# Decoder layer: biased attention, gated retention, top-6 mixture of experts

A Trainium2 kernel in raw Bass, and a series of changes to it. Each change is traced through the code, then its result is given.

The kernel processes 4096 rows as 32 tiles of 128, and in phases such as attention every engine gets a list of stages with lags: in step s the helper `tiles` runs a stage of lag l on tile s - l, in the order of the list. In the attention phase the tensor engine projects `xt[u]`, forms scores, transposes probabilities and multiplies them with the values, while the scalar and vector engines evacuate PSUM, apply the softmax and normalise. Later phases mix with the context, route rows to experts and add the expert results. Buffers indexed by `u` alternate between tiles, and only semaphores order the engines: `ev(name, t)` awaits t + 7 increments (times the increments per tile), of which the first six come from `credit`. Loads of `xt[u]` are counted on `xt_ld0` and `xt_ld1`, 16 per load.

## The inputs

The reference program's inputs, by name, type and shape:

~~~text
x: float32 [64, 64, 256]
ctx_2048: float32 [64, 64, 256]
L0_attn_qkv_w: float32 [768, 256]
L0_attn_qkv_b: float32 [768]
L0_attn_out_w: float32 [256, 256]
L0_attn_out_b: float32 [256]
L0_attn_alibi_slopes: float32 [16]
L0_xattn_Wh: float32 [2, 128, 128]
L0_xattn_wg_w: float32 [256, 256]
L0_xattn_wo_w: float32 [256, 256]
L0_xattn_gn_gamma: float32 [256]
L0_xattn_gn_beta: float32 [256]
L0_ffn_gate_w: float32 [64, 256]
L0_ffn_experts_w1: float32 [64, 176, 256]
L0_ffn_experts_w2: float32 [64, 256, 176]
L0_ffn_shared_gate_up: float32 [704, 256]
L0_ffn_shared_down: float32 [256, 352]
~~~

## The kernel

This version passes the check below. Parts that the changes do not touch are left out, as marked.

~~~python
from contextlib import ExitStack
import math
import numpy as np
import concourse.bass as bass
from concourse import mybir
F32 = mybir.dt.float32
BF16 = mybir.dt.bfloat16
I32 = mybir.dt.int32
U32 = mybir.dt.uint32
ACT = mybir.ActivationFunctionType
ALU = mybir.AluOpType
AX = mybir.AxisListType.X
P = 128
B, S, D = 64, 64, 256
T = B * S
NT = T // P
H, HD = 16, 16
VD = HD + 1
RH = 2
E, I, K = 64, 176, 6
IC = I // 2
SH = 2 * I
SC = 3
SE = (0, P, SH - P)
BLOCKS = T * K // P + E
FILL = 4
BW = BLOCKS + 8
WS1, WS2 = 4, 8
ROW = D + 2 * K
NOWHERE = 1 << 20
SPARE = BLOCKS - 1
HUGE = 3e38
CHOSEN = 1 << 16
ORD = NT + 1
ORDER = [8 * m + 2 * g + par for g in range(4) for m in range(2) for par in range(2)]
LN_EPS, GN_EPS = 1e-5, 1e-3
PAGE = ("need", "start", "filled", "beyond", "taken", "base", "place", "moved", "kept", "top")
PER_TILE = {"pt_ready": 2, "pt_evac": 2, "w1_copied": 4, "w2_copied": 4, "h_ready": 2, "gu_ready": 2, "uplace_done": 2, "page_steps": len(PAGE)}
IM = 128
IR = I - IM
IQ = 64
W1 = 2 * (IM + IQ)
UW = W1 + 2 * D
QUAD_CREDIT = {"ux_evac": 4, "silu_done": 5, "y_evac": 6}
CREDIT = 6
def decoder_layer(nc, a, out):
    listd = nc.dram_tensor("expert_rows", ((BLOCKS + 1) * P, ROW), F32, kind="Internal").ap()
    yd = nc.dram_tensor("expert_results", (T * K, D), F32, kind="Internal").ap()
    with ExitStack() as ctx:
        def sb(name, shape, dt=F32):
            return ctx.enter_context(nc.sbuf_tensor(name, shape, dt))
        sems = {}
        def sem(name):
            if name not in sems:
                sems[name] = ctx.enter_context(nc.semaphore(name))
            return sems[name]
        def ev(name, t):
            n = PER_TILE.get(name, 1)
            return sem(name), (t + 1 + CREDIT) * n
        def paged(step, t):
            return sem("page_steps"), (t + CREDIT) * len(PAGE) + PAGE.index(step) + 1
        def clipped(name, t):
            return ev(name, min(t, NT - 1) if isinstance(t, int) else t)
        def half(name, t, h):
            return sem(name), (t + CREDIT) * 2 + h + 1
        def credit(eng, *names):
            for name in names:
                eng.sem_inc(sem(name), QUAD_CREDIT.get(name, CREDIT) * PER_TILE.get(name, 1))
        def drain(lags, ways, since, until=None):
            deep = -(-max(l for l, _ in lags) // ways) * ways
            for s in range(NT + since, NT + (deep if until is None else until)):
                for l, f in lags:
                    if 0 <= s - l < NT:
                        f((s - l) // ways, (s - l) % ways)
        def tiles(eng, lags, ways=2, until=None):
            deep = -(-max(l for l, _ in lags) // ways) * ways
            for s in range(deep):
                for l, f in lags:
                    if s - l >= 0:
                        f((s - l) // ways, (s - l) % ways)
            with eng.Fori(0, (NT - deep) // ways) as i:
                for r in range(ways):
                    for l, f in lags:
                        f(i + (deep + r - l) // ways, (r - l) % ways)
            drain(lags, ways, 0, until)
        def but_last(f):
            def stage(k, u):
                if not (isinstance(k, int) and 2 * k + u == NT - 1):
                    f(k, u)
            return stage
        def expert_of(group, v):
            return (group & (E - 1)) + ((group >> (4 + 2 * v)) & 3) if v else group & (E - 1)
        def quad(name, q):
            return sem(name), q + 1 + QUAD_CREDIT[name]
# ... lines 95 to 97 left out
            def words_of(q):
                return [eng.value_load(table[0:1, bass.ds(q * per + v, 1)], min_val=0, max_val=top - 1) for v in range(per)]
# ... lines 100 to 126 left out
                    def load_ahead(s):
                        for l in ahead:
                            for n in range(s * per, (s + 1) * per):
                                eng.reg_load(ahead[l][n], table[0:1, bass.ds(i * (2 * per) + (deep - l + 2) * per + n, 1)])
# ... lines 131 to 136 left out
        def const(name, src, shape, dt=F32):
            consts[name] = (sb("c_" + name, shape, dt), src)
            return consts[name][0]
# ... lines 140 to 264 left out
        def carve(count, n):
            i = x_used[0]
            x_used[0] += count * n
            return arena[:, i:i + count * n].rearrange("p (b n) -> p b n", b=count)
# ... lines 269 to 284 left out
        psum = ctx.enter_context(nc.psum_tensor("psum", [P, 8, 512], F32))
        def bank(i, n=2):
            return psum[:, i, 0:n * P].rearrange("p (c n) -> p c n", c=n)
# ... lines 288 to 307 left out
        def rows(t):
            return bass.ds(t * P, P)
        def slot(buf, t):
            names = "bcd"[:len(buf.shape) - 2]
            spaced = " ".join(names)
            return buf[:, bass.ds(t, 1)].rearrange(f"p a {spaced} -> p (a {names[0]}) {' '.join(names[1:])}")
        def load(eng, dst, src, name):
            eng.dma_start(dst, src).then_inc(sem(name), 16)
        def ld(name, k, u, n=1):
            return sem(f"{name}{u}"), 16 * n * (k + 1)
        def stored(name, k, u):
            return sem(f"{name}{u}"), 16 * (k + 1)
        def prime(eng, *names):
            for name in names:
                n = primed[0]
                primed[0] += 1
                eng.dma_start(junk[0:1, n:n + 1], a["ident"][0:1, n:n + 1]).then_inc(sem(name), 16)
        def two(stage):
            return lambda k, u: stage(2 * k + u // 2, u % 2)
# ... lines 327 to 332 left out
        def load_consts(eng, name, wanted):
            for c in wanted:
                eng.dma_start(consts[c][0][:], consts[c][1]).then_inc(sem(name), 16)
        def settle(eng):
            eng.sem_inc(sem("waits_passed"), 1)
        @block.sync
        def _(sp):
            load_consts(sp, "qkv_consts", qkv_consts[0:1])
            for t in range(2):
                load(sp, xt[t][:], a["x_t"][:, t * P:(t + 1) * P].rearrange("(c p) n -> p c n", p=P), f"xt_ld{t}")
            load_consts(sp, "first_consts", first_consts)
            sp.wait_ge(sem("zeroed"), 4)
            def load_a(k, u):
                t = 2 * k + u
                sp.wait_ge(*ev("xnb_done", t - 2))
                load(sp, xn[u][:], a["x"][rows(2 * k + u), :], f"xn_ld{u}")
# ... lines 349 to 355 left out
            def load_b(k, u):
                t = 2 * k + u
                sp.wait_ge(*ev("a_added", t - 2))
                load(sp, cbt[u][:], a["ctx_t"][:, bass.ds(t * P, P)].rearrange("(c p) n -> p c n", p=P), f"cbt_ld{u}")
            tiles(sp, [(0, load_a), (0, fill), (6, load_b)])
            def load_c(k, u):
                t = 4 * k + u
                sp.wait_ge(*ev("zw_ready", t - 4))
                load(sp, cn[u], a["ctx"][rows(t), :], f"cn_ld{u}")
            sp.wait_ge(*ev("s_ready", NT - 1))
            tiles(sp, [(0, load_c)], ways=4)
            prime(sp, "out_st0", "out_st1", "out_st2", "out_st3")
            sp.wait_ge(*ev("zw_ready", NT - 1))
            def load_up(e, i):
                sp.dma_start(ring1[:, i, :], a["w_experts"][bass.ds(e, 1), :, 0:W1].rearrange("a p n -> (a p) n"))\
                  .then_inc(sem("w1_ld"), 16)
            def load_down(e, i):
                sp.dma_start(ring2[:, i, :], a["w_experts"][bass.ds(e, 1), :, W1:UW].rearrange("a p n -> (a p) n"))\
                  .then_inc(sem("w2_ld"), 16)
# ... lines 375 to 389 left out
            for e in range(WS1, WS2 - 1):
                when_free(e, WS1, "w1_ld", "w1_copied")
                load_up(e, e % WS1)
            with sp.Fori(0, (E - WS2) // WS2) as k:
                for i in range(WS2):
                    e = WS2 * k + i + WS2 - 1
                    when_free(e, WS1, "w1_ld", "w1_copied")
                    load_up(e, (i + WS2 - 1) % WS1)
                    when_free(e + 1, WS2, "w2_ld", "w2_copied")
                    load_down(e + 1, i)
            when_free(E - 1, WS1, "w1_ld", "w1_copied")
            load_up(E - 1, (E - 1) % WS1)
            units = sp.value_load(units_n[0:1, 0:1], min_val=T * K // P // 8, max_val=BLOCKS // 8)
            for u in range(2):
                sp.wait_ge(sem(f"y_out{u}"), units * 64 + 16)
                settle(sp)
            def load_e(k, u):
                t = 4 * k + u
                sp.wait_ge(*ev("ln3_sum", t - 4))
                load(sp, y6[u].rearrange("p k n -> p (k n)"),
                     yd.rearrange("(t k) n -> t (k n)", k=K)[rows(t), :], f"y6_ld{u}")
            tiles(sp, [(0, load_e)], ways=4)
        @block.tensor
        def _(pe):
            credit(pe, "qk_ready", "v_ready", "s_ready", "pt_ready", "o_ready", "ot_ready", "r_ready",
                   "xbt_ready", "mxt_ready", "a_added", "zw_ready", "co_ready", "ct_ready",
                   "cr_ready", "x2t_ready", "lg_ready", "gu_ready", "rank_ready", "sd_ready",
                   "ux_ready", "h_ready", "y_ready")
            pe.wait_ge(sem("qkv_consts"), n_qkv)
            def project_v(k, u):
                t = 2 * k + u
                pe.wait_ge(*ev("v_evac", t - 1))
                pe.wait_ge(*ev("ot_evac", t - 3))
                if isinstance(t, int) and t == 1:
                    pe.wait_ge(sem("first_consts"), n_first)
                    for h in range(RH):
                        m = pe.matmul(ps_ot[:, h, :], wht[:, h, :], wht[:, h, :], start=True, stop=True)
                    m.then_inc(sem("m2_ready"), 1)
                for b in range(2):
                    for c in range(2):
                        for par in range(2):
                            col = 2 * D + par * P
                            q = pe.matmul(ps_v[par * S:(par + 1) * S, b, :], xt[u][:, c, b * S:(b + 1) * S],
                                          wqkv[:, c, col:col + P], start=c == 0, stop=c == 1)
                q.then_inc(sem("v_ready"), 1)
            def project_qk(k, u):
                t = 2 * k + u
                pe.wait_ge(*ld("xt_ld", k, u))
                pe.wait_ge(*ev("q_evac", t - 1))
                for m in range(2):
                    for ps, first_col in ((ps_q, 0), (ps_k, D)):
                        for c in range(2):
                            col = first_col + m * P
                            q = pe.matmul(ps[m], wqkv[:, c, col:col + P], xt[u][:, c, :],
                                          start=c == 0, stop=c == 1)
                q.then_inc(sem("qk_ready"), 1)
            def prob_transpose(h):
                def stage(k, u):
                    t = 2 * k + u
                    if h == 0:
                        pe.wait_ge(*ev("exp_done", t))
                    pe.wait_ge(*half("pt_evac", t + h - 1, 1 - h))
                    for g in range(4):
                        g2 = 4 * h + g
                        q = pe.transpose(ps_pt[:, g, :], prob[u][:, 2 * g2:2 * g2 + 2, :]
                                         .rearrange("p a s -> p (a s)"), ident[:])
                    q.then_inc(sem("pt_ready"), 1)
                return stage
            def out_project(k, u):
                t = 2 * k + u
                pe.wait_ge(*ev("ot_evac", t))
                pe.wait_ge(*clipped("s_read", t + 2))
                pe.wait_ge(*ev("ln1_sum", t - 1))
                for c in range(2):
                    q = pe.matmul(ps_r, ot[u][:, c, :], wout[:, c, :], start=c == 0, stop=c == 1)
                q.then_inc(sem("r_ready"), 1)
            def scores(k, u):
                t = 2 * k + u
                pe.wait_ge(*ev("q_evac", t))
                pe.wait_ge(*ev("s_read", t - 1))
                pe.wait_ge(*ev("xbt_evac", t - 5))
                pe.wait_ge(*ev("mxt_evac", t - 6))
                if not isinstance(t, int) or t > 6:
                    pe.wait_ge(*ev("a_kept", t - 7))
# ... lines 474 to 480 left out
                q.then_inc(sem("s_ready"), 1)
            def out_transpose(k, u):
                t = 2 * k + u
                pe.wait_ge(*ev("o_norm", t))
                pe.wait_ge(*clipped("v_evac", t + 2))
                for c in range(2):
                    q = pe.transpose(ps_ot[:, c, :], on[u][:, c * P:(c + 1) * P], ident[:])
                q.then_inc(sem("ot_ready"), 1)
            def attend(k, u):
                t = 2 * k + u
                pe.wait_ge(*ev("pt_evac", t))
                pe.wait_ge(*ev("v_evac", t))
                pe.wait_ge(*ev("o_norm", t - 1))
                for g in range(8):
                    for b in range(2):
                        q = pe.matmul(ps_o[b * S:(b + 1) * S, 2 * VD * g:2 * VD * (g + 1)],
                                      pt[u][:, g, b * S:(b + 1) * S], vbd[u][:, b, 2 * VD * g:2 * VD * (g + 1)],
                                      start=True, stop=True)
                q.then_inc(sem("o_ready"), 1)
            def b_transpose(k, u):
                t = 2 * k + u
                pe.wait_ge(*ev("ln1_done", t))
                pe.wait_ge(*clipped("s_read", t + 4))
                pe.wait_ge(*ev("xbt_evac", t - 1))
                for c in range(2):
                    q = pe.transpose(ps_bt[:, c, :], xb[u][:, c * P:(c + 1) * P], ident[:])
                q.then_inc(sem("xbt_ready"), 1)
            def b_mix(k, u):
                t = 2 * k + u
                pe.wait_ge(*ev("xbt_evac", t))
                pe.wait_ge(*ev("mxt_evac", t - 1))
                if isinstance(t, int) and t == 0:
                    pe.wait_ge(sem("m2_done"), 1)
                for h in range(RH):
                    q = pe.matmul(ps_bm[:, h, :], m2[:, h, :], slot(xtall, t)[:, h, :], start=True, stop=True)
                q.then_inc(sem("mxt_ready"), 1)
            def b_scores(k, u):
                t = 2 * k + u
                pe.wait_ge(*ev("mxt_evac", t))
                pe.wait_ge(*ld("cbt_ld", k, u))
                pe.wait_ge(*clipped("s_read", t + 6))
                pe.wait_ge(*ev("a_kept", t - 1))
                for h in range(RH):
                    for b in range(2):
                        own = slice(b * S, (b + 1) * S)
                        q = pe.matmul(ps_a[own, h, :], cbt[u][:, h, own], mxt[u][:, h, own], start=True, stop=True)
                q.then_inc(sem("a_added"), 1)
            tiles(pe, [(1, project_v), (8, b_scores), (6, b_transpose), (7, b_mix), (2, prob_transpose(0)), (4, out_project),
                       (1, scores), (2, prob_transpose(1)), (3, out_transpose), (0, project_qk), (2, attend)])
            pe.wait_ge(*ev("ln1_sum", NT - 1))
            pe.wait_ge(sem("late_consts"), n_late)
            pe.wait_ge(*ev("a_kept", NT - 1))
            for h in range(RH):
                q = pe.matmul(ps_ad[:, h, :], pair[:], adiag[:, h, :], start=True, stop=True)
            q.then_inc(sem("ad_ready"), 1)
            pe.wait_ge(sem("abd_done"), 2)
            def c_z_gate(k, u):
                t = 4 * k + u
                pe.wait_ge(*ld("cn_ld", k, u))
                pe.wait_ge(*ev("w_evac", t - 1))
                for h in range(RH):
                    q = pe.matmul(ps_z[:, h, :], cn[u][:, h * P:(h + 1) * P], abd[:, h, :], start=True, stop=True)
                for m in range(2):
                    for c in range(2):
                        q = pe.matmul(ps_w[:, m, :], wg[:, c, m * P:(m + 1) * P], slot(xtall, t)[:, c, :],
                                      start=c == 0, stop=c == 1)
                q.then_inc(sem("zw_ready"), 1)
            def c_out(k, u):
                t = 2 * k + u
                pe.wait_ge(*ev("z_evac", t))
                pe.wait_ge(*ev("gn_done", t - 1))
                for h in range(RH):
                    q = pe.matmul(ps_co[:, h * P:(h + 1) * P], zt[u][:, h, :], wh[:, h, :], start=True, stop=True)
                q.then_inc(sem("co_ready"), 1)
            def c_transpose(k, u):
                t = 2 * k + u
                pe.wait_ge(*ev("gn_done", t))
                pe.wait_ge(*ev("yt_done", t - 1))
                for c in range(2):
                    q = pe.transpose(ps_ct[:, c, :], ln["gn", u][5][:, c * P:(c + 1) * P], ident[:])
# ... lines 561 to 604 left out
            def shared_down(k, u):
# ... lines 606 to 611 left out
                q.then_inc(sem("sd_ready"), 1)
            tiles(pe, [(0, c_z_gate), (4, two(ranks)), (2, two(c_project)), (3, x2_transpose), (0, two(c_out)),
                       (1, two(c_transpose)), (3, two(router)), (4, two(but_last(shared_up(0)))), (5, two(shared_down)),
                       (4, two(but_last(shared_up(1))))], 4, until=4)
# ... lines 616 to 658 left out
                m.then_inc(sem("h_ready"), 1)
                for v in range(4):
                    for c in range(2):
                        m = pe.matmul(ps_hm[:, v * P:(v + 1) * P], uw[:, 4 * u + v, c * (IM + IQ):c * (IM + IQ) + IM],
                                      uxt[:, 8 * u + 2 * v + c, :], start=c == 0, stop=c == 1)
                m.then_inc(sem("h_ready"), 1)
            def b_x_t(k, u):
                q = 2 * k + u
                pe.wait_ge(sem(f"ur_ld{u}"), 64 * (k + 1))
                pe.wait_ge(*quad("ux_evac", q - 1))
                for v in range(4):
                    for c in range(2):
                        m = pe.transpose(ps_ux[:, v // 2, (2 * (v % 2) + c) * P:(2 * (v % 2) + c + 1) * P],
                                         ur[:, 4 * u + v, c * P:(c + 1) * P], ident[:])
                m.then_inc(sem("ux_ready"), 1)
            quads(pe, [(1, b_x_t), (4, b_down), (2, b_up)])
        @block.scalar
        def _(act):
            load_consts(act, "qkv_consts", qkv_consts[1:])
            load_consts(act, "bias_consts", bias_consts)
            act.preload_act_table(ACT.Exp)
            credit(act, "v_evac", "ln1_done", "gn_done", "ln2_done", "ln3_done", "q_evac", "exp_done", "pt_evac", "ot_evac", "xbt_evac", "z_evac", "w_evac", "yt_done",
                   "x2t_evac", "lg_evac", "ntop_done", "wexp_done", "tope_done", "th_done",
                   "silu_done", "y_evac")
            act.wait_ge(sem("qkv_consts"), n_qkv)
            act.activation(bqs[:], bqk[:, 0:2], ACT.Copy, scale=float(HD) ** -0.5).then_inc(sem("bqs_done"), 1)
            act.wait_ge(sem("bqs_done"), 1)
            act.wait_ge(sem("vbd_zeroed"), 6)
            def load_xt(k, u):
                t = 2 * k + u
                if not isinstance(t, int) or t >= 2:
                    act.wait_ge(*ev("v_ready", t - 2))
                    load(act, xt[u][:], a["x_t"][:, bass.ds(t * P, P)].rearrange("(c p) n -> p c n", p=P), f"xt_ld{u}")
            def norm_apply(name, t, u, src, dst=None):
                act.wait_ge(*ev(name + "_rstd", t))
                _, _, _, _, rs, y = ln[name, u]
                act.activation(y[:] if dst is None else dst, src, ACT.Identity, bias=shift[name, u][1][:],
                               scale=rs[:]).then_inc(sem(name + "_done"), 1)
            def apply1(k, u):
                act.wait_ge(*ev("xb_kept", 2 * k + u - 2))
                act.wait_ge(*ev("xbt_ready", 2 * k + u - 2))
                norm_apply("ln1", 2 * k + u, u, ln["ln1", u][0][:], xb[u][:])
            def q_evac(k, u):
                t = 2 * k + u
                act.wait_ge(*ev("k_evac", t))
                act.wait_ge(*ev("s_ready", t - 2))
                for m in range(2):
                    q = act.activation(qt[u][:, m, :], ps_q[m], ACT.Identity, bias=bqs[:, m:m + 1], scale=float(HD) ** -0.5)
                q.then_inc(sem("q_evac"), 1)
            def exps(k, u):
                t = 2 * k + u
                act.wait_ge(*ev("centred", t))
                act.activation(prob[u][:], prob[u][:], ACT.Exp).then_inc(sem("exp_done"), 1)
            def pt_evac(h):
                def stage(k, u):
                    t = 2 * k + u
                    if h == 0:
                        act.wait_ge(*ev("o_ready", t - 2))
                    act.wait_ge(*half("pt_ready", t, h))
                    act.activation(pt[u][:, 4 * h:4 * h + 4, :], ps_pt, ACT.Copy).then_inc(sem("pt_evac"), 1)
                return stage
            def v_evac(k, u):
                t = 2 * k + u
                act.wait_ge(*ev("v_ready", t))
                act.wait_ge(*ev("o_ready", t - 2))
                if isinstance(t, int) and t == 1:
                    act.wait_ge(sem("first_consts"), n_first)
                    act.wait_ge(sem("m2_ready"), 1)
                    act.activation(m2[:], ps_ot, ACT.Copy).then_inc(sem("m2_done"), 1)
                for par in range(2):
                    own = slice(par * S, (par + 1) * S)
                    q = act.activation(vbd[u][own].rearrange("p b (g a d) -> p b g a d", a=2, d=VD)[:, :, :, par, 0:HD],
                                       ps_v[own].rearrange("p b (g d) -> p b g d", d=HD), ACT.Copy)
                q.then_inc(sem("v_evac"), 1)
            def ot_evac(k, u):
                t = 2 * k + u
                act.wait_ge(*ev("ot_ready", t))
                act.wait_ge(*ev("r_ready", t - 2))
                for c in range(2):
                    q = act.activation(ot[u][:, c, :], ps_ot[:, c, :], ACT.Identity, bias=bv[:, c:c + 1])
                q.then_inc(sem("ot_evac"), 1)
            def xbt_evac(k, u):
                t = 2 * k + u
                act.wait_ge(*ev("xbt_ready", t))
                act.activation(slot(xtall, t), ps_bt, ACT.Copy).then_inc(sem("xbt_evac"), 1)
            tiles(act, [(3, exps), (2, v_evac), (2, q_evac), (7, xbt_evac), (3, pt_evac(0)), (0, load_xt), (6, apply1),
                        (3, pt_evac(1)), (4, ot_evac)])
            act.wait_ge(sem("late_consts"), n_late)
            def z_evac(k, u):
                t = 2 * k + u
                act.wait_ge(*ev("zw_ready", t))
                act.wait_ge(*ev("co_ready", t - 2))
                act.activation(zt[u][:], ps_z, ACT.Copy).then_inc(sem("z_evac"), 1)
            def w_evac(k, u):
                t = 2 * k + u
                act.wait_ge(*ev("zw_ready", t))
                act.wait_ge(*ev("gt_done", t - 2))
                act.activation(wt[u][:], ps_w, ACT.Relu).then_inc(sem("w_evac"), 1)
            def group_apply(k, u):
                t = 2 * k + u
                act.wait_ge(*ev("ct_ready", t - 2))
                act.wait_ge(*ev("pair_done", t))
                act.activation(ln["gn", u][5][:], ps_co, ACT.Identity, bias=pair_sh[u][:, 0:1],
                               scale=pair_rs[u][:, 0:1]).then_inc(sem("gn_done"), 1)
            def apply2(k, u):
                t = 4 * k + u
                act.wait_ge(*ev("scattered", t - 4))
                act.wait_ge(*ev("xsh_done", t - 4))
                act.activation(row[u][:, D + K:ROW], slot(places, t), ACT.Copy)
                act.wait_ge(*ev("pair_done", t + 2))
                own = u % 2
                act.activation(row[u][:, 0:D], ln["ln2", u % 2][0][:], ACT.Identity, bias=pair_sh[own][:, 1:2],
                               scale=pair_rs[own][:, 1:2]).then_inc(sem("ln2_done"), 1)
            def scale_shift(k, u):
                t = 2 * k + u
                act.wait_ge(*ev("ct_ready", t))
                act.wait_ge(*ev("gt_done", t - 2))
# ... lines 776 to 779 left out
            def x2t_evac(k, u):
                t = 2 * k + u
                act.wait_ge(*ev("x2t_ready", t))
                act.wait_ge(*ev("gu_ready", t - 2))
                act.activation(x2t[u][:], ps_x2t, ACT.Copy).then_inc(sem("x2t_evac"), 1)
            def lg_evac(k, u):
                t = 2 * k + u
                act.wait_ge(*ev("lg_ready", t))
                act.wait_ge(*ev("rest_done", t - 2))
                act.activation(lg[u][:, 0:E], ps_lg, ACT.Copy).then_inc(sem("lg_evac"), 1)
            def top6_negative(k, u):
                t = 2 * k + u
                act.wait_ge(*ev("top_done", t))
                act.wait_ge(*ev("wexp_done", t - 2))
                act.activation(ntop[u][:], top[u][:, 0:1], ACT.Copy, scale=-1.0).then_inc(sem("ntop_done"), 1)
# ... lines 795 to 799 left out
            def top6_float(k, u):
                t = 4 * k + u
                act.wait_ge(*ev("topi_done", t))
                act.activation(row[u][:, D:D + K], topi[u % 2][:, 0:K], ACT.Copy).then_inc(sem("tope_done"), 1)
            def th_g(k, u):
                t = 2 * k + u
                act.wait_ge(*half("gu_ready", t, 0))
                act.wait_ge(*ev("sg_done", t - 2))
                act.activation(th[u], ps_g, ACT.Tanh, scale=0.5).then_inc(sem("th_done"), 1)
            tiles(act, [(3, apply2), (0, two(z_evac)), (1, two(group_apply)), (4, two(top6_negative)), (3, two(x2t_evac)),
                        (4, top6_float), (0, two(w_evac)), (1, two(scale_shift)), (3, two(lg_evac)), (4, two(th_g)),
                        (4, two(w_exp))], ways=4)
# ... lines 812 to 838 left out
            def apply3(k, u):
                act.wait_ge(*stored("out_st", k, u))
                norm_apply("ln3", 4 * k + u, u, ln["ln3", u][0][:])
            def store_e(k, u):
                t = 4 * k + u
                act.wait_ge(*ev("ln3_done", t))
                act.dma_start(out[rows(t), :], ln["ln3", u][5][:]).then_inc(sem(f"out_st{u}"), 16)
            tiles(act, [(0, apply3), (0, store_e)], ways=4)
            for u in range(4):
                act.wait_ge(sem(f"out_st{u}"), 16 * (NT // 4 + 1))
        @block.gpsimd
        def _(pool):
# ... lines 851 to 874 left out
            def add_bias(k, u):
                t = 2 * k + u
                pool.wait_ge(*ld("xn_ld", k, u))
                pool.wait_ge(*ev("ln1_sum", t - 2))
                pool.tensor_tensor(xnb[u][:], xn[u][:], bout[:], ALU.add).then_inc(sem("xnb_done"), 1)
            tiles(pool, [(0, add_bias), (2, rstd("ln1", 0))])
            pool.wait_ge(sem("filled"), 16 * 2 * NT)
            def pair_rstd(t, u):
# ... lines 883 to 888 left out
            def pair(k, u):
                pair_rstd(4 * k + u, u % 2)
# ... lines 891 to 901 left out
            def scatter_end(k, u):
                pool.wait_ge(sem(f"scatter{u}"), 16 * K * (k + 1))
                pool.sem_inc(sem("scattered"), 1)
            tiles(pool, [(1, pair), (5, scatter), (6, scatter_end)], ways=4)
            pool.wait_ge(sem("tables"), 1)
            def scatter_result(k, u):
# ... lines 908 to 915 left out
            pool.drain()
            tiles(pool, [(0, rstd("ln3", 0, 4))], ways=4)
        @block.vector
        def _(dve):
# ... lines 920 to 929 left out
            dve.memset(sdn[0:32, 2, :], 0.0).then_inc(sem("zeroed"), 1)
            credit(dve, "k_evac", "s_read", "max_done", "centred", "rinv_done", "o_norm", "ln1_sum",
                   "ln1_stat", "ln1_mv", "mxt_evac", "gn_stat", "gn_mv", "gt_done",
                   "ln2_sum", "ln2_stat", "ln2_mv", "top_done", "topi_done",
                   "gn_ve", "ln2_ve", "gn_nm", "ln2_nm", "pair_done", "topm_done", "rest_done", "mask_done", "page_steps",
# ... lines 935 to 943 left out
            def norm_stats(name, t, u, src, ways=2):
                norm_sums(name, t, u, src)
                norm_mean(name, t, u, ways)
            def norm_sums(name, t, u, src):
                dve.bn_stats(ln[name, u][1][:], src).then_inc(sem(name + "_stat"), 1)
            def norm_mean(name, t, u, ways=2):
# ... lines 950 to 953 left out
                dve.bn_aggr(mv[:], st[:]).then_inc(sem(name + "_mv"), 1)
            def o_inverse(k, u):
                t = 2 * k + u
                dve.wait_ge(*ev("o_ready", t))
                dve.wait_ge(*ev("o_norm", t - 2))
                dve.reciprocal(rinv[u][:], ps_o.rearrange("p (h d) -> p h d", d=VD)[:, :, HD]).then_inc(sem("rinv_done"), 1)
            def o_norm(k, u):
                t = 2 * k + u
                dve.wait_ge(*ev("rinv_done", t))
                dve.wait_ge(*ev("ot_ready", t - 2))
                dve.tensor_tensor(on[u][:].rearrange("p (h d) -> p h d", h=H),
                                  ps_o.rearrange("p (h d) -> p h d", d=VD)[:, :, 0:HD],
                                  rinv[u][:].unsqueeze(2).to_broadcast([P, H, HD]), ALU.mult)\
                   .then_inc(sem("o_norm"), 1)
            def k_evac(k, u):
                t = 2 * k + u
                dve.wait_ge(*ev("qk_ready", t))
                dve.wait_ge(*ev("s_ready", t - 2))
                for m in range(2):
                    q = dve.scalar_tensor_tensor(kt[u][:, m, :, :], ps_k[m].unsqueeze(1).to_broadcast([P, 2, P]),
                                                 bqk[:, 2 + m:3 + m], kpar[:].unsqueeze(2).to_broadcast([P, 2, P]),
                                                 ALU.add, ALU.mult)
                q.then_inc(sem("k_evac"), 1)
            def residual1(k, u):
                t = 2 * k + u
                dve.wait_ge(*ev("r_ready", t))
                dve.wait_ge(*ev("xnb_done", t))
                dve.wait_ge(*ev("ln1_done", t - 2))
                dve.tensor_tensor(ln["ln1", u][0][:], ps_r, xnb[u][:], ALU.add).then_inc(sem("ln1_sum"), 1)
            def sums1(k, u):
                t = 2 * k + u
                dve.wait_ge(*ev("ln1_sum", t))
                norm_sums("ln1", t, u, ln["ln1", u][0][:])
            def mean1(k, u):
                norm_mean("ln1", 2 * k + u, u)
            def softmax(k, u):
                t = 2 * k + u
                dve.wait_ge(*ev("s_ready", t))
                dve.wait_ge(*ev("pt_ready", t - 2))
                dve.tensor_tensor(prob[u][:].rearrange("p (g r) s -> p g (r s)", g=4), ps_s,
                                  bias[:].rearrange("p (g r) s -> p g (r s)", g=4), ALU.add)\
                   .then_inc(sem("s_read"), 1)
                dve.wait_ge(*ev("s_read", t))
                dve.tensor_reduce(mx[u][:], prob[u][:], AX, ALU.max).then_inc(sem("max_done"), 1)
                dve.wait_ge(*ev("max_done", t))
                dve.tensor_tensor(prob[u][:], prob[u][:], mx[u][:].unsqueeze(2).to_broadcast([P, H, S]),
                                  ALU.subtract).then_inc(sem("centred"), 1)
            def keep_x1(k, u):
                t = 2 * k + u
                dve.wait_ge(*ev("ln1_done", t))
                dve.tensor_copy(slot(xall, t), xb[u][:]).then_inc(sem("xb_kept"), 1)
            def mxt_evac(k, u):
                t = 2 * k + u
                dve.wait_ge(*ev("mxt_ready", t))
                dve.wait_ge(*ev("a_added", t - 2))
                dve.tensor_copy(mxt[u][:], ps_bm).then_inc(sem("mxt_evac"), 1)
            def keep_a(k, u):
                t = 2 * k + u
                dve.wait_ge(*ev("a_added", t))
                dve.wait_ge(*ev("a_kept", t - 1))
                if isinstance(t, int) and t == 0:
                    dve.memset(adiag[:], 0.0).then_inc(sem("bias_done"), 1)
                    dve.wait_ge(sem("bias_done"), 2)
                dve.tensor_tensor(adiag[:], adiag[:], ps_a, ALU.add).then_inc(sem("a_kept"), 1)
            tiles(dve, [(1, softmax), (0, k_evac), (4, residual1), (2, o_inverse), (7, keep_a), (4, sums1), (2, o_norm), (6, mxt_evac),
                        (4, mean1), (6, keep_x1)])
            dve.wait_ge(sem("late_consts"), n_late)
            dve.wait_ge(sem("ad_ready"), 1)
            dve.tensor_tensor(araw[:], ps_ad, decay[:], ALU.mult).then_inc(sem("araw_done"), 1)
            dve.wait_ge(sem("araw_done"), 1)
            dve.tensor_scalar(afloor[:], araw[:], 1.0, None, ALU.max).then_inc(sem("araw_done"), 1)
            dve.wait_ge(sem("araw_done"), 2)
            for b in range(2):
                half_ = slice(b * S, (b + 1) * S)
                dve.scalar_tensor_tensor(abd[half_, :, half_], araw[half_, :, :], -1.0, afloor[half_, :, :],
                                         ALU.mult, ALU.max)\
                   .then_inc(sem("abd_done"), 1)
            dve.wait_ge(sem("first_consts"), n_first)
            dve.scalar_tensor_tensor(tri[:], ident[:], float(CHOSEN), tri_f[:], ALU.mult, ALU.add).then_inc(sem("zeroed"), 1)
            dve.memset(fill[:], 0.0)
            dve.memset(kept_pages[:], 0.0)
            dve.memset(ones_f[:], 1.0)
            for u in range(2):
                dve.memset(lg[u][:, E:E + 2], HUGE)
                dve.memset(topm[u][:, K:8], HUGE)
                dve.memset(pair_ve[u][:], 1.0)
                dve.memset(pair_nm[u][:], 0.0)
            dve.memset(pages[1][:], float((E - 1) * P))
            dve.tensor_scalar(current[:], iota_e[:, 0:E], float(P), None, ALU.mult).then_inc(sem("pages_begun"), 1)
            dve.wait_ge(sem("pages_begun"), 1)
            dve.wait_ge(sem("zeroed"), 5)
            def pair_in(name, col, ahead):
                def stage(k, u):
                    t = 4 * k + u
                    own = (u + ahead) % 2
                    mv = ln[name, u % 2][2]
                    dve.wait_ge(*ev(name + "_mv", t))
# ... lines 1051 to 1062 left out
            def pair_shift(k, u):
                pair_product(4 * k + u, u % 2)
            def group_sums(k, u):
                t = 2 * k + u
                dve.wait_ge(*ev("co_ready", t))
                norm_sums("gn", t, u, ps_co)
            def group_mean(k, u):
                norm_mean("gn", 2 * k + u, u)
# ... lines 1071 to 1082 left out
            def sums2(k, u):
                t = 2 * k + u
                dve.wait_ge(*ev("ln2_sum", t))
                norm_sums("ln2", t, u, ln["ln2", u][0][:])
            def mean2(k, u):
                norm_mean("ln2", 2 * k + u, u)
# ... lines 1089 to 1094 left out
            def top6_only(k, u):
                t = 2 * k + u
                dve.wait_ge(*ev("top_done", t))
                dve.tensor_copy(topm[u][:, 0:K], top[u][:, 0:K]).then_inc(sem("topm_done"), 1)
# ... lines 1099 to 1119 left out
            def page_need(k, u):
                dve.wait_ge(*ev("rank_read", 2 * k + u))
                dve.tensor_scalar(need[:], after[:], float(P), float(P), ALU.is_gt, ALU.mult).then_inc(sem("page_steps"), 1)
            def page_start(k, u):
                t = 2 * k + u
                dve.wait_ge(*paged("need", t))
                dve.tensor_tensor_scan(pages[u][:], ones_f[:], need[:], pages[1 - u][:, E - 1:E], ALU.mult, ALU.add)                   .then_inc(sem("page_steps"), 1)
            def page_filled(k, u):
                dve.tensor_tensor(fill[:], after[:], need[:], ALU.subtract).then_inc(sem("page_steps"), 1)
# ... lines 1129 to 1133 left out
            def page_taken(k, u):
                t = 2 * k + u
                dve.scalar_tensor_tensor(taken_now[:], after[:], float(P), pages[u][:], ALU.is_gt, ALU.mult)\
                   .then_inc(sem("page_steps"), 1)
            def page_base(k, u):
                t = 2 * k + u
                dve.wait_ge(*paged("beyond", t))
                dve.scalar_tensor_tensor(base[:], current[:], float(P), jump[:], ALU.add, ALU.max).then_inc(sem("page_steps"), 1)
            def page_place(k, u):
                dve.wait_ge(*paged("base", 2 * k + u))
                dve.tensor_tensor(place[:], offset[:], base[:], ALU.add).then_inc(sem("page_steps"), 1)
            def page_moved(k, u):
                t = 2 * k + u
                dve.wait_ge(*paged("taken", t))
                dve.tensor_tensor(current[:], current[:], taken_now[:], ALU.max).then_inc(sem("page_steps"), 1)
# ... lines 1149 to 1153 left out
            def page_top(k, u):
                dve.wait_ge(*paged("place", 2 * k + u))
                settle(dve)
                dve.max(top_place[:], place[:]).then_inc(sem("page_steps"), 1)
# ... lines 1158 to 1173 left out
            def add_shared(k, u):
                t = 4 * k + u
                dve.wait_ge(*ev("sd_ready", t))
                dve.wait_ge(*ev("ln2_done", t))
                dve.tensor_tensor(slot(xall, t), ps_sd, row[u][:, 0:D], ALU.add).then_inc(sem("xsh_done"), 1)
            tiles(dve, [(1, pair_shift), (6, add_shared), (5, two(shared_gate)), (4, two(page_offsets)),
                        (4, two(page_need)), (4, two(page_start)), (5, two(shared_mul)), (4, two(page_filled)),
                        (4, two(page_beyond)), (4, two(page_taken)), (2, two(residual2)), (4, two(page_base)),
# ... lines 1182 to 1187 left out
            def done(q):
                steps[0] += 1
                q.then_inc(sem("tab"), 1)
                dve.wait_ge(sem("tab"), steps[0])
# ... lines 1192 to 1272 left out
            def copy_up_later(k, u, group):
                if not (u == 0 and isinstance(k, int) and k == 0):
                    copy_up(k, u, group)
# ... lines 1276 to 1295 left out
            def add_slot(j):
                def stage(k, u):
                    t = 4 * k + u
                    r = ln["ln3", u][0]
                    if j == 0:
                        dve.wait_ge(*ld("y6_ld", k, u))
                        dve.wait_ge(*ev("ln3_done", t - 4))
                    else:
# ... lines 1304 to 1309 left out
            def sums3(k, u):
                dve.wait_ge(*ev("ln3_sum", 4 * k + u))
                norm_sums("ln3", 4 * k + u, u, ln["ln3", u][0][:])
            def mean3(k, u):
                norm_mean("ln3", 4 * k + u, u, 4)
            tiles(dve, [(2, sums3), (0, add_slot(0)), (1, add_slot(3)), (2, mean3), (0, add_slot(1)), (1, add_slot(4)),
                        (0, add_slot(2)), (1, add_slot(5))], ways=4)
def _shape_constants():
# ... lines 1318 to 1324 left out
    dec_t = np.tile(dec.transpose(2, 0, 1), (2, 1, 1))
# ... lines 1326 to 1339 left out
def kernel(x, ctx_2048, L0_attn_qkv_w, L0_attn_qkv_b, L0_attn_out_w, L0_attn_out_b, L0_attn_alibi_slopes,
# ... lines 1341 to 1376 left out
    aps = {n: nc.dram_tensor("in_" + n, v.shape, F32, kind="ExternalInput").ap() for n, v in arrays.items()}
    out = nc.dram_tensor("out_rows", (T, D), F32, kind="ExternalOutput").ap()
# ... lines 1379 to 1382 left out
~~~

## The check

Each version is built for the chip and then run in the instruction-level simulator with its race detector on. The run must end, and the outputs must be finite and agree with the reference within bounds. A version can fail by a data race (a PSUM bank conflict among them), a semaphore race, a deadlock, NaN or inf, wrong values, a read of memory that it has not written, or a refusal by the build. The simulator fills memory that was never written with NaN and refuses most reads of bytes that still belong to an earlier tile.

## Change 1, to the kernel above

~~~diff
--- before.py
+++ after.py
@@ -418,6 +418,7 @@
             pe.wait_ge(sem("qkv_consts"), n_qkv)
             def project_v(k, u):
                 t = 2 * k + u
+                pe.wait_ge(*ld("xt_ld", k, u))
                 pe.wait_ge(*ev("v_evac", t - 1))
                 pe.wait_ge(*ev("ot_evac", t - 3))
                 if isinstance(t, int) and t == 1:
@@ -741,7 +742,7 @@
                 t = 2 * k + u
                 act.wait_ge(*ev("xbt_ready", t))
                 act.activation(slot(xtall, t), ps_bt, ACT.Copy).then_inc(sem("xbt_evac"), 1)
-            tiles(act, [(3, exps), (2, v_evac), (2, q_evac), (7, xbt_evac), (3, pt_evac(0)), (0, load_xt), (6, apply1),
+            tiles(act, [(2, v_evac), (3, exps), (2, q_evac), (7, xbt_evac), (3, pt_evac(0)), (0, load_xt), (6, apply1),
                         (3, pt_evac(1)), (4, ot_evac)])
             act.wait_ge(sem("late_consts"), n_late)
             def z_evac(k, u):
@@ -1015,8 +1016,8 @@
                     dve.memset(adiag[:], 0.0).then_inc(sem("bias_done"), 1)
                     dve.wait_ge(sem("bias_done"), 2)
                 dve.tensor_tensor(adiag[:], adiag[:], ps_a, ALU.add).then_inc(sem("a_kept"), 1)
-            tiles(dve, [(1, softmax), (0, k_evac), (4, residual1), (2, o_inverse), (7, keep_a), (4, sums1), (2, o_norm), (6, mxt_evac),
-                        (4, mean1), (6, keep_x1)])
+            tiles(dve, [(0, k_evac), (7, keep_a), (6, mxt_evac), (0, softmax), (3, residual1), (1, o_inverse), (3, sums1), (1, o_norm),
+                        (3, mean1), (5, keep_x1)])
             dve.wait_ge(sem("late_consts"), n_late)
             dve.wait_ge(sem("ad_ready"), 1)
             dve.tensor_tensor(araw[:], ps_ad, decay[:], ALU.mult).then_inc(sem("araw_done"), 1)
~~~

This change adds an `xt_ld` wait to `project_v`, puts `v_evac` before `exps`, and reorders the vector stages, with `softmax` and most later stages one step earlier. Two things are to be checked: whether `keep_a` and `mxt_evac` supply the counts `scores` awaits before `softmax` blocks on `s_ready`, and whether `v_evac`, ahead of `exps`, waits only on work that can finish without that `exps`.

In vector step t the list runs `k_evac` of tile t, `keep_a` of t - 7, `mxt_evac` of t - 6, then `softmax` of t. `scores` of tile t awaits exactly `mxt_evac` of t - 6 and `a_kept` of t - 7. Those two stages await `b_mix` of t - 6 and `b_scores` of t - 7, which stand before `scores` of t in tensor step t + 1. `b_scores` there needs `s_read` of t - 1, `mxt_evac` of t - 7 and `a_kept` of t - 8, all from vector step t - 1. `b_mix` needs `xbt_evac` of t - 6, and `b_transpose` ahead of it needs `ln1_done` of t - 5, both from scalar step t + 1, which needs nothing of vector step t. `k_evac` needs `project_qk` of t, from tensor step t. Both counts arrive before `softmax` blocks.

In scalar step t + 2, `v_evac` of tile t stands before `exps` of t - 1. It awaits `attend` of t - 2, last in tensor step t, and `project_v` of t, first in step t + 1. These need `pt_evac` of t - 2, `v_evac` of t - 1 and `ot_evac` of t - 3, all from scalar step t + 1. `exp_done` of t - 1 is first awaited by `prob_transpose(0)`, after `project_v` in that tensor step, so no cycle forms.

Verdict: it passes the check.

Result: the version passed the check.

## Change 2, on top of change 1

~~~diff
--- before.py
+++ after.py
@@ -435,7 +435,6 @@
                 q.then_inc(sem("v_ready"), 1)
             def project_qk(k, u):
                 t = 2 * k + u
-                pe.wait_ge(*ld("xt_ld", k, u))
                 pe.wait_ge(*ev("q_evac", t - 1))
                 for m in range(2):
                     for ps, first_col in ((ps_q, 0), (ps_k, D)):
@@ -526,8 +525,8 @@
                         own = slice(b * S, (b + 1) * S)
                         q = pe.matmul(ps_a[own, h, :], cbt[u][:, h, own], mxt[u][:, h, own], start=True, stop=True)
                 q.then_inc(sem("a_added"), 1)
-            tiles(pe, [(1, project_v), (8, b_scores), (6, b_transpose), (7, b_mix), (2, prob_transpose(0)), (4, out_project),
-                       (1, scores), (2, prob_transpose(1)), (3, out_transpose), (0, project_qk), (2, attend)])
+            tiles(pe, [(0, project_v), (0, project_qk), (7, b_scores), (5, b_transpose), (1, prob_transpose(0)), (6, b_mix),
+                       (3, out_project), (0, scores), (1, prob_transpose(1)), (2, out_transpose), (1, attend)])
             pe.wait_ge(*ev("ln1_sum", NT - 1))
             pe.wait_ge(sem("late_consts"), n_late)
             pe.wait_ge(*ev("a_kept", NT - 1))
@@ -688,7 +687,7 @@
             def load_xt(k, u):
                 t = 2 * k + u
                 if not isinstance(t, int) or t >= 2:
-                    act.wait_ge(*ev("v_ready", t - 2))
+                    act.wait_ge(*ev("qk_ready", t - 2))
                     load(act, xt[u][:], a["x_t"][:, bass.ds(t * P, P)].rearrange("(c p) n -> p c n", p=P), f"xt_ld{u}")
             def norm_apply(name, t, u, src, dst=None):
                 act.wait_ge(*ev(name + "_rstd", t))
@@ -742,7 +741,7 @@
                 t = 2 * k + u
                 act.wait_ge(*ev("xbt_ready", t))
                 act.activation(slot(xtall, t), ps_bt, ACT.Copy).then_inc(sem("xbt_evac"), 1)
-            tiles(act, [(2, v_evac), (3, exps), (2, q_evac), (7, xbt_evac), (3, pt_evac(0)), (0, load_xt), (6, apply1),
+            tiles(act, [(3, exps), (2, v_evac), (2, q_evac), (7, xbt_evac), (3, pt_evac(0)), (0, load_xt), (6, apply1),
                         (3, pt_evac(1)), (4, ot_evac)])
             act.wait_ge(sem("late_consts"), n_late)
             def z_evac(k, u):
~~~

This change runs most tensor stages one step earlier, leaves the `xt_ld` wait only in `project_v`, makes `load_xt` wait on `qk_ready`, and puts `exps` before `v_evac`. Two things are to be checked: whether both projections read `xt[u]` only between its load and the next `load_xt` into it, and whether the new stage order leaves no cycle among the engines' waits, notably around `scores` and `out_transpose`.

Both projections now have lag 0, with `project_v` first. `project_v` of tile t awaits `ld("xt_ld", k, u)`, and `project_qk` of the same tile follows it. The Trainium skill's TensorE page says that matmuls start and complete in program order, so the wait covers `project_qk`, which streams `xt[u]` as its moving operand. The last matmul of `project_qk` increments `qk_ready`. When `load_xt` of t + 2 sees that count for tile t, both projections of t have finished reading.

Tensor step t runs `scores` of t eighth. Its `q_evac` of t sits in scalar step t + 2 behind `exps` of t - 1, fed by vector step t - 1, and `v_evac` of t, fed by the first tensor stage of step t. `k_evac` of t, first in vector step t, needs `project_qk` of t and `scores` of t - 2. `xbt_evac` of t - 5, `mxt_evac` of t - 6 and `a_kept` of t - 7 follow `b_transpose`, `b_mix` and `b_scores`, all ahead of `scores`.

`out_transpose` of t - 2 awaits `v_evac` of t, which precedes that `q_evac`, and `o_norm` of t - 2, from vector step t - 1. Neither wait closes a circle.

Verdict: it passes the check.

Result: the version passed the check.

## Change 3, on top of change 1

~~~diff
--- before.py
+++ after.py
@@ -418,7 +418,6 @@
             pe.wait_ge(sem("qkv_consts"), n_qkv)
             def project_v(k, u):
                 t = 2 * k + u
-                pe.wait_ge(*ld("xt_ld", k, u))
                 pe.wait_ge(*ev("v_evac", t - 1))
                 pe.wait_ge(*ev("ot_evac", t - 3))
                 if isinstance(t, int) and t == 1:
@@ -742,7 +741,7 @@
                 t = 2 * k + u
                 act.wait_ge(*ev("xbt_ready", t))
                 act.activation(slot(xtall, t), ps_bt, ACT.Copy).then_inc(sem("xbt_evac"), 1)
-            tiles(act, [(2, v_evac), (3, exps), (2, q_evac), (7, xbt_evac), (3, pt_evac(0)), (0, load_xt), (6, apply1),
+            tiles(act, [(3, exps), (2, v_evac), (2, q_evac), (7, xbt_evac), (3, pt_evac(0)), (0, load_xt), (6, apply1),
                         (3, pt_evac(1)), (4, ot_evac)])
             act.wait_ge(sem("late_consts"), n_late)
             def z_evac(k, u):
~~~

This change removes the `xt_ld` wait from `project_v` and puts `exps` back before `v_evac` in the scalar engine's schedule. Two things are to be checked: whether every `project_v` still reads `xt[u]` only after that tile's load has landed, and whether the `softmax` result that `exps` awaits can be produced without the `v_evac` now queued behind it.

The tensor list is `(1, project_v)` first and `(0, project_qk)` near the end. `project_qk` of tile t runs in step t and begins with `pe.wait_ge(*ld("xt_ld", k, u))`, which asks for 16 * (k + 1). `project_v` of t comes in step t + 1 of the same stream, so that load has already landed. The next load into the buffer, `load_xt` of t + 2, awaits `v_ready` of t and cannot overwrite it earlier.

In scalar step t + 3, `exps` of tile t stands before `v_evac` of t + 1. It awaits `centred` of t, from `softmax` of t in vector step t, which needs `scores` of t in tensor step t + 1. Ahead of that `scores`, `project_v` of t awaits `v_evac` of t - 1 and `ot_evac` of t - 3, both from scalar step t + 1. `q_evac` of t lies in scalar step t + 2 behind `v_evac` of t, itself fed by that `project_v` and by `attend` of t - 2 from tensor step t. `v_evac` of t + 1 is first awaited by `out_transpose` of t - 1 in tensor step t + 2, after `scores` of t. The softmax can finish without it.

Verdict: it passes the check.

Result: the version passed the check.

## Change 4, to the kernel above

~~~diff
--- before.py
+++ after.py
@@ -687,7 +687,7 @@
             def load_xt(k, u):
                 t = 2 * k + u
                 if not isinstance(t, int) or t >= 2:
-                    act.wait_ge(*ev("v_ready", t - 2))
+                    act.wait_ge(*ev("qk_ready", t - 2))
                     load(act, xt[u][:], a["x_t"][:, bass.ds(t * P, P)].rearrange("(c p) n -> p c n", p=P), f"xt_ld{u}")
             def norm_apply(name, t, u, src, dst=None):
                 act.wait_ge(*ev(name + "_rstd", t))
~~~

This change makes `load_xt` wait on `qk_ready` of the tile two back instead of `v_ready`. Two things are to be checked: whether `project_v` of that earlier tile has finished reading `xt[u]` before `load_xt` overwrites it, and whether the awaited `qk_ready` count can be reached without any scalar stage queued behind `load_xt`.

On the tensor engine `project_qk` of tile t - 2 runs in step t - 2 and `project_v` of t - 2 in step t - 1, so `qk_ready` by itself does not cover the second reader of `xt[u]`. In scalar step t, however, `(2, v_evac)` stands before `(0, load_xt)`. `v_evac` of tile t - 2 opens with `act.wait_ge(*ev("v_ready", t))` for its own tile, a count of t + 5, which is 7 when `load_xt` handles tile 2. That is the very count the old wait asked for. The load is issued later in the same scalar stream, so it goes out only after the last matmul of `project_v` of t - 2 has completed. `v_evac` starts in step 2, so every `load_xt` of t >= 2 is covered.

Matmuls complete in program order, so `qk_ready` of t - 2 is incremented before `v_ready` of t - 2. Once `v_evac` has passed its wait, the count that `load_xt` asks for is already there. None of `apply1`, `pt_evac(1)` or `ot_evac`, queued behind it, has to run first.

Verdict: it passes the check.

Result: the version passed the check.

## Change 5, on top of change 2

~~~diff
--- before.py
+++ after.py
@@ -687,7 +687,7 @@
             def load_xt(k, u):
                 t = 2 * k + u
                 if not isinstance(t, int) or t >= 2:
-                    act.wait_ge(*ev("qk_ready", t - 2))
+                    act.wait_ge(*ev("v_ready", t - 2))
                     load(act, xt[u][:], a["x_t"][:, bass.ds(t * P, P)].rearrange("(c p) n -> p c n", p=P), f"xt_ld{u}")
             def norm_apply(name, t, u, src, dst=None):
                 act.wait_ge(*ev(name + "_rstd", t))
@@ -741,7 +741,7 @@
                 t = 2 * k + u
                 act.wait_ge(*ev("xbt_ready", t))
                 act.activation(slot(xtall, t), ps_bt, ACT.Copy).then_inc(sem("xbt_evac"), 1)
-            tiles(act, [(3, exps), (2, v_evac), (2, q_evac), (7, xbt_evac), (3, pt_evac(0)), (0, load_xt), (6, apply1),
+            tiles(act, [(2, v_evac), (3, exps), (2, q_evac), (7, xbt_evac), (3, pt_evac(0)), (0, load_xt), (6, apply1),
                         (3, pt_evac(1)), (4, ot_evac)])
             act.wait_ge(sem("late_consts"), n_late)
             def z_evac(k, u):
~~~

This change makes `load_xt` wait on `v_ready` of the tile two back instead of `qk_ready`, and puts `v_evac` before `exps`. Two things are to be checked: whether `project_qk` of that earlier tile has finished reading `xt[u]` before `load_xt` overwrites it, and whether `v_evac` waits only on work that can finish without the `exps` now behind it.

In the version it starts from, tensor step t - 2 runs `project_v` and then `project_qk` of tile t - 2, so `v_ready` alone does not cover the later reads of `xt[u]`. Scalar step t, though, runs `q_evac` of t - 2 before `load_xt` of t. `q_evac` begins with `act.wait_ge(*ev("k_evac", t))` for its own tile, a count of t + 5. The vector engine's `k_evac` of t - 2 increments it only after awaiting `qk_ready` of t - 2, which the last matmul of `project_qk` raises. The load follows in the same scalar stream, so both projections have finished reading. `q_evac` starts in step 2, as do these loads.

In scalar step t + 2, `v_evac` of tile t is first and `exps` of t - 1 second. `v_evac` awaits `attend` of t - 2, last in tensor step t - 1, and `project_v` of t, first in step t. Those need `pt_evac` of t - 2, `v_evac` of t - 1 and `ot_evac` of t - 3, all in scalar step t + 1. `exp_done` of t - 1 is first awaited by `prob_transpose(0)`, after `project_v` in tensor step t. No circle closes.

Verdict: it passes the check.

Result: the version passed the check.

## Change 6, to the kernel above

~~~diff
--- before.py
+++ after.py
@@ -418,6 +418,7 @@
             pe.wait_ge(sem("qkv_consts"), n_qkv)
             def project_v(k, u):
                 t = 2 * k + u
+                pe.wait_ge(*ld("xt_ld", k, u))
                 pe.wait_ge(*ev("v_evac", t - 1))
                 pe.wait_ge(*ev("ot_evac", t - 3))
                 if isinstance(t, int) and t == 1:
@@ -1015,7 +1016,7 @@
                     dve.memset(adiag[:], 0.0).then_inc(sem("bias_done"), 1)
                     dve.wait_ge(sem("bias_done"), 2)
                 dve.tensor_tensor(adiag[:], adiag[:], ps_a, ALU.add).then_inc(sem("a_kept"), 1)
-            tiles(dve, [(1, softmax), (0, k_evac), (4, residual1), (2, o_inverse), (7, keep_a), (4, sums1), (2, o_norm), (6, mxt_evac),
+            tiles(dve, [(1, softmax), (0, k_evac), (4, residual1), (2, o_inverse), (8, keep_a), (4, sums1), (2, o_norm), (7, mxt_evac),
                         (4, mean1), (6, keep_x1)])
             dve.wait_ge(sem("late_consts"), n_late)
             dve.wait_ge(sem("ad_ready"), 1)
~~~

This change adds a wait on `xt_ld` to `project_v` and runs `mxt_evac` and `keep_a` one step later in the vector engine's schedule. Two things are to be checked: whether the `xt_ld` count that `project_v` awaits is reached without any work queued behind that wait, and whether the `mxt_evac` and `a_kept` counts that `scores` awaits can be reached before `softmax` needs that tile's `s_ready`.

`project_qk` of tile t has lag 0 and already awaits `ld("xt_ld", k, u)`, which is 16 * (k + 1). `project_v` of the same tile has lag 1, so it repeats that wait one tensor step later. The count only rises, so the added wait finds it reached and depends on nothing behind it.

Vector step 7 now runs `softmax` of tile 6 first and `mxt_evac` of tile 0 only after `o_norm`, because the lags are 1 and 7. `scores` of tile 6 awaits `ev("mxt_evac", t - 6)`, a count of 7. `credit` supplies 6, so the evacuation of tile 0 must supply the seventh. `softmax` of tile 6 awaits `s_ready` at 13, while the credit of 6 and `scores` of tiles 0 to 5 give 12.

The Trainium skill's PSUM page calls the VectorE queue strict FIFO, so `mxt_evac` cannot pass the blocked `softmax`. Thus `softmax` waits for `scores` of tile 6, `scores` waits for `mxt_evac` of tile 0, and `mxt_evac` waits behind `softmax`. `keep_a` at lag 8 would close the same circle for tile 7, but tile 6 comes first. The kernel deadlocks.

Verdict: it deadlocks.

Result: the version deadlocked.

~~~text
DeadlockException: Deadlock detected!
simulate(): machine quiescent with 42 timeline(s) still parked — deadlock:
  core 0 I-1355: parked on DeviceAcquire { device: Engine { engine: PE, component: WAIT_STAGE }, role: OTHER, parts: DeviceParts { mask: 65535, mode: 0 } }
  core 0 I-1355: parked on SemWait { wait: SyncWait { sync_type: semaphore, id: 160, ant_name: Some("mxt_evac"), wait_mode: sem_ge_imm, wait_value: Some(7), wait_reg: None }, receive_overhead_ns: 29 }
  core 0 I-1356: parked on DeviceAcquire { device: Engine { engine: PE, component: WAIT_STAGE }, role: OTHER, parts: DeviceParts { mask: 65535, mode: 0 } }
  core 0 I-1357: parked on DeviceAcquire { device: Engine { engine: PE, component: WAIT_STAGE }, role: OTHER, parts: DeviceParts { mask: 65535, mode: 0 } }
[cut]
~~~
